# A change to a kernel

A Trainium2 kernel in raw Bass. Each change is traced through the code before it is run; then its result is given, and at the end why.

## The inputs

From the reference program:

~~~python
kernel_name = 'mk_adaln_ffn_d2_seqx_r8_6b408c'
~~~

The reference program's inputs, by name, type and shape:

~~~text
x: float32 [8, 256, 128]
cond_1024: float32 [8, 128]
L0_cond_weight: float32 [128, 128]
L0_ffn_Wqkv: float32 [6, 128, 3072]
L0_ffn_q_scale: float32 [6, 64]
L0_ffn_k_scale: float32 [6, 64]
L0_ffn_Wo: float32 [6, 1024, 128]
L0_ffn_ln_g: float32 [6, 128]
L0_ffn_ln_b: float32 [6, 128]
L0_ffn_W1: float32 [6, 128, 682]
L0_ffn_b1: float32 [6, 682]
L0_ffn_W2: float32 [6, 341, 128]
L0_ffn_b2: float32 [6, 128]
L1_cond_weight: float32 [256, 256]
L1_cond_bias: float32 [256]
L1_ffn_weight: float32 [128, 128]
L1_ffn_bias: float32 [128]
~~~

## The kernel

This version passes the check below. Parts that the changes do not touch are left out, as marked.

~~~python
from contextlib import ExitStack
import numpy as np
import concourse.bass as bass
from concourse import mybir
ALU = mybir.AluOpType
ACT = mybir.ActivationFunctionType
AX = mybir.AxisListType
F32 = mybir.dt.float32
BF16 = mybir.dt.bfloat16
I32 = mybir.dt.int32
P = 128
B, T, D = 8, 256, 128
L = 6
HEADS, DH = 16, 64
INNER = HEADS * DH
W = 32
FF = 341
FB = [(0, 128), (128, 128), (256, 85)]
NG, GB = 2, 4
CH, NC = 64, 4
UT = GB * CH
HP = HEADS // 2
CREDIT = 2
# ... lines 24 to 26 left out
def rope_tables():
    half = np.arange(0, DH, 2, dtype=np.float32)
# ... lines 29 to 34 left out
    scale = (base[None, :] ** power[:, None]).astype(np.float32)
    scale = np.concatenate([scale, scale], -1)
# ... lines 37 to 40 left out
    tabs = tabs.reshape(4, T // W, W, DH).transpose(2, 0, 1, 3)
    return np.ascontiguousarray(np.tile(tabs, (GB, 1, 1, 1))).astype(np.float32)
def window_masks():
    i, j = np.arange(W)[:, None], np.arange(2 * W)[None, :]
    inside = (j >= i) & (j <= i + W)
# ... lines 46 to 52 stand in the diff
            return ctx.enter_context(nc.sbuf_tensor(name, shape, dt))
        def sem(name):
# ... lines 55 to 60 stand in the diff
        edge = sb("edge", [P, NC + 1, B])
        xs = sb("xs", [P, 2, GB, W])
        xs1 = sb("xs1", [P, GB, CH])
        wqkv_s = sb("wqkv_s", [P, 3 * INNER])
        wo_s = sb("wo_s", [P, 8, D])
        w1_s = sb("w1_s", [P, 2 * FF])
        w2_s = sb("w2_s", [P, 3, D])
        small_s = sb("small_s", [P, 9])
# ... lines 69 to 74 left out
        id_b = sb("id_b", [P, P], BF16)
        mean_w = sb("mean_w", [P, P])
        consts = sb("consts", [P, 4])
        warm = sb("warm", [P, 2])
        sq = sb("sq", [P, 2, 1024])
        rot = sb("rot", [P, 2, 1024])
        rot2 = sb("rot2", [P, 2, 1024])
# ... lines 82 to 85 left out
        rn = sb("rn", [P, 4, HEADS])
        qT = sb("qT", [P, 2, HP, GB, W])
        kT = [sb(f"kT{g}", [P, 3, HP, GB, W]) for g in range(NG)]
        v = [sb(f"v{g}", [P, 3, INNER]) for g in range(NG)]
        mx = sb("mx", [P, 2, HEADS])
        sm = sb("sm", [P, 2, HEADS])
        rs = sb("rs", [P, 2, HEADS])
        prob = sb("prob", [P, 2, HEADS, 2 * W])
        probT = sb("probT", [P, 2, 2, HP, 2, W])
        oT = sb("oT", [P, GB, 2, 4, 2, W])
        xc = sb("xc", [P, UT])
        xcs = sb("xcs", [P, UT])
        lv = sb("lv", [P, UT])
        rv = sb("rv", [P, UT])
        xn = sb("xn", [P, UT])
        xg = sb("xg", [P, UT])
        gl = sb("gl", [P, 3, UT])
        hh = sb("hh", [P, 3, UT])
# ... lines 104 to 127 left out
        names = ("xs_ready edge_kept table_ready "
# ... lines 129 to 132 left out
                 "add_K0 add_Q0 add_K1 add_Q1 scaled_K0 scaled_Q0 scaled_K1 scaled_Q1 "
                 "cp_K0 cp_Q0 cp_K1 cp_Q1 cp_V0 cp_V1 "
                 "mm_S0 mm_S1 max0 max1 sub0 sub1 exp0 exp1 sum0 sum1 rec0 rec1 prob0 prob1 probT0 probT1 "
                 "mm_O oT_ready mm_Y x1_ready xs1_body xs1_ready mm_mean xc_ready xcs_ready mm_var lv_ready "
# ... lines 137 to 143 stand in the diff
        loaded = sem("loaded")
        dve_at = sem("dve_at")
        pe_at = sem("pe_at")
        act_at = sem("act_at")
        pool_at = sem("pool_at")
        inp_ready = sem("inp_ready")
        cell_mm = sem("cell_mm")
        gate_ready = sem("gate_ready")
# ... lines 152 to 163 left out
        def unit(l, c, g):
            return l * (NC * NG) + c * NG + g
        def after(n):
            return n + 1 + CREDIT
        def group(buf, g, start):
            return buf[:, GB * g:GB * g + GB, bass.ds(start, CH)]
        def by_seq(ap):
# ... lines 171 to 186 stand in the diff
            for dst, src in ((x0[:], xT), (cnd[:, 0, :], condT), (wc_s[:], w_cond), (base_tab[:], tables),
                             (mask_f[:], masks), (id_f[:], ident),
                             (cellx[:], w_cell[0:P, :]), (cellh[:], w_cell[P:2 * P, :]),
                             (cellb[:], b_cell), (bo_s[:], b_out),
# ... lines 191 to 220 stand in the diff
                sp.dma_start(outT[:, bass.ds(k * (CH * B), CH * B)], fin[:]).then_inc(stored, 16)
            sp.wait_ge(stored, 16 * (NC + 1))
        @block.gpsimd
        def _(pool):
# ... lines 225 to 235 left out
            pool.memset(consts[:, 2:3], 1e-8).then_inc(ready, 1)
            for n in names:
                pool.sem_inc(s[n], CREDIT)
            for g in range(NG):
# ... lines 240 to 266 stand in the diff
            pe.matmul(att[:, 0, 0:B], wc2[:], cnd[:, 2, :], start=True, stop=True).then_inc(pe_at, 1)
            pe.wait_ge(dve_at, 12)
            for b in range(B):
                mm = pe.matmul(pair[:, b // 4, 256 * (b % 4):256 * (b % 4) + 256], wc_s[:], xm[:, b, :],
                               start=(b % 2 == 0), stop=True, skip_group_check=True)
            mm.then_inc(pe_at, 1)
            def project(name, w, col, par, n, waits):
                for q, val in waits:
                    pe.wait_ge(q, val)
                for half in range(2):
                    mm = pe.matmul(pair[:, par, 512 * half:512 * half + 512],
                                   xs[:, w].rearrange("p b i -> p (b i)"),
                                   wqkv_s[:, col + 512 * half:col + 512 * half + 512], start=True, stop=True)
                mm.then_inc(s["mm_" + name], 1)
            def turn(t, par, n, waits):
                pe.wait_ge(s["scaled_" + kq[t]], after(n))
                for q, val in waits:
                    pe.wait_ge(q, val)
                for hp in range(HP):
# ... lines 286 to 371 stand in the diff
                            pe.wait_ge(k_kept[g], 16 * (m + 1))
                        else:
                            pe.wait_ge(s["cp_K1"], after(n))
                            pe.wait_ge(s["cp_Q1"], after(n))
                        for r in range(2):
                            pe.matmul(att[:, 2 * w + r, :], id_b[:],
# ... lines 378 to 394 stand in the diff
            with pe.Fori(0, NC) as k:
                for blk in range(2):
                    pe.wait_ge(gate_ready, k * CH + TB * blk + 1)
                    for half in range(2):
# ... lines 399 to 402 left out
                        mm = pe.matmul(out, cellx[:, D * half:D * half + D],
                                       x[:, :, bass.ds(1 + k * CH + TB * blk, TB)].rearrange("p b t -> p t b"),
                                       start=False, stop=False, skip_group_check=True)
                    for t in range(TB * blk, TB * blk + TB):
# ... lines 407 to 409 left out
                        for half in range(2):
                            col = 16 * (t % TB) + 8 * half
                            mm = pe.matmul(att[:, blk, col:col + B], cellh[:, D * half:D * half + D],
# ... lines 413 to 415 left out
                for j in range(4):
                    mm = pe.transpose(pair[:, 0, P * j:P * j + P],
                                      hist[:, 1 + 16 * j:17 + 16 * j, :].rearrange("p t b -> p (t b)"), id_f[:])
                mm.then_inc(y_tr, 1)
                pe.wait_ge(q_at, QSTEPS * (k + 2))
                for j in range(4):
                    mm = pe.transpose(pair[:, 1, P * j:P * j + P],
                                      qz[:, 4 * j:4 * j + 4, :].rearrange("p k j -> p (k j)"), id_f[:])
                mm.then_inc(xd_tr, 1)
                pe.wait_ge(xd_ready, k + 1)
# ... lines 426 to 431 stand in the diff
            act.activation(cnd[:, 3, :], att[:, 0, 0:B], ACT.Ln, bias=consts[:, 2:3]).then_inc(act_at, 1)
            act.wait_ge(act_at, 2)
            act.activation(cnd[:, 4, :], cnd[:, 3, :], ACT.Exp, scale=-0.5).then_inc(act_at, 1)
            def squares(t, n):
                act.wait_ge(s["mm_" + kq[t]], after(n))
                act.wait_ge(s["ss_" + kq[t - 2]], n + CREDIT if t < 2 else after(n))
                act.activation(sq[:, t % 2, :], pair[:, PAIR_OF[t], :], ACT.Square).then_inc(s["sq_" + kq[t]], 1)
            def norms(t, n):
                act.wait_ge(s["ssc_" + kq[t]], after(n))
                act.activation(lg[:, t, :], ss[:, t, :], ACT.Ln, scale=float(2 ** 20)).then_inc(s["ln_" + kq[t]], 1)
                act.wait_ge(s["ln_" + kq[t]], after(n))
# ... lines 443 to 500 stand in the diff
                for t in range(CH):
                    act.wait_ge(cell_mm, k * CH + t + 1)
                    act.activation(gates[:, t % 2, :], att[:, t // TB, 16 * (t % TB):16 * (t % TB) + 16],
                                   ACT.Tanh).then_inc(gate_ready, 1)
        @block.vector
        def _(dve):
            def same(out, in_):
                return dve.tensor_scalar(out, in_, 1.0, None, ALU.mult)
# ... lines 509 to 557 left out
            def layer_start(l):
                dve.wait_ge(s_w["scales"], 16 * (l + 1))
                for k in range(2):
                    ins = dve.tensor_tensor(
                        tab[:, 2 * k:2 * k + 2].rearrange("p k w d -> p (k w) d"),
                        base_tab[:, 2 * k:2 * k + 2].rearrange("p k w d -> p (k w) d"),
                        sc_s[:, k, :].unsqueeze(1).broadcast_to([P, 2 * (T // W), DH]), ALU.mult)
                ins.then_inc(s["table_ready"], 1)
                dve.wait_ge(s["table_ready"], l + 1 + CREDIT)
            def rope(t, n, c):
                w, kind, buf = t // 2, 2 * (1 - t % 2), t % 2
                src = kv_order(pair[:, PAIR_OF[t], :])
                dve.wait_ge(s["sq_" + kq[t]], after(n))
                dve.wait_ge(s["tr_" + kq[t - 2]], n + CREDIT if t < 2 else after(n))
                def table(j):
                    return tab[:, j, bass.ds(2 * c + w, 1), :].broadcast_to([P, HEADS, DH])
                dve.tensor_tensor(kv_order(rot[:, buf, :]), src, table(kind), ALU.mult)
                dve.tensor_tensor(rot2[:, buf, :].rearrange("p (h q x) -> p h q x", q=2, x=DH // 2)[:, :, ::-1, :],
                                  src.rearrange("p h (q x) -> p h q x", q=2),
                                  table(kind + 1).rearrange("p h (q x) -> p h q x", q=2),
                                  ALU.mult).then_inc(s["rope_" + kq[t]], 1)
                dve.tensor_reduce(ss[:, t, :], kv_order(sq[:, buf, :]), AX.X, ALU.add).then_inc(s["ss_" + kq[t]], 1)
                dve.wait_ge(s["ss_" + kq[t]], after(n))
                dve.tensor_scalar(ss[:, t, :], ss[:, t, :], 1e-24, None, ALU.max).then_inc(s["ssc_" + kq[t]], 1)
            def newton(t, n):
                dve.wait_ge(s["ex_" + kq[t]], after(n))
                dve.tensor_tensor(rr[:, t, :], r0[:, t, :], r0[:, t, :], ALU.mult).then_inc(s["n1_" + kq[t]], 1)
                dve.wait_ge(s["n1_" + kq[t]], after(n))
                dve.scalar_tensor_tensor(rr[:, t, :], rr[:, t, :], -0.5, ss[:, t, :], ALU.mult,
                                         ALU.mult).then_inc(s["n2_" + kq[t]], 1)
# ... lines 588 to 593 stand in the diff
                    tn = unit(tl, tc, tg)
# ... lines 595 to 675 stand in the diff
            link(dve.tensor_scalar(cellh[:, 0:D], cellh[:, 0:D], 0.5, None, ALU.mult))
            link(dve.tensor_scalar(cellb[:, 0:D], cellb[:, 0:D], 1.0, 0.5, ALU.add, ALU.mult))
            assert chain[0] == CELL_AT, chain
# ... lines 679 to 683 left out
            with dve.Fori(0, NC) as k:
# ... lines 685 to 698 left out
                dve.tensor_copy(xdT[:], pair[:, 1, 0:512]).then_inc(xd_ready, 1)
                dve.tensor_copy(hist[:, 0, :], hist[:, CH, :]).then_inc(hist_kept, 1)
                dve.wait_ge(hist_kept, k + 2)
                dve.wait_ge(out_mm, k + 1)
                dve.wait_ge(stored, 16 * (k + 1))
                dve.scalar_tensor_tensor(fin[:].rearrange("p (t b) -> p t b", b=B),
                                         pair[:, 1, 512:1024].rearrange("p (t b) -> p t b", b=B), bo_s[:],
# ... lines 706 to 711 stand in the diff
           L0_ffn_ln_g, L0_ffn_ln_b, L0_ffn_W1, L0_ffn_b1, L0_ffn_W2, L0_ffn_b2, L1_cond_weight,
           L1_cond_bias, L1_ffn_weight, L1_ffn_bias):
    import concourse.bacc as bacc
# ... lines 715 to 717 left out
    wo = a["L0_ffn_Wo"].reshape(L, 4, 4, 2, 32, D).transpose(0, 2, 4, 1, 3, 5).reshape(L, P, 8 * D)
    w2 = np.zeros((L, P, 3, D), f)
    b1 = np.zeros((L, P, 6), f)
    for k, (f0, fn) in enumerate(FB):
        w2[:, 0:fn, k] = a["L0_ffn_W2"][:, f0:f0 + fn]
        for half in range(2):
            b1[:, 0:fn, 3 * half + k] = a["L0_ffn_b1"][:, FF * half + f0:FF * half + f0 + fn]
    smalls = np.concatenate([a["L0_ffn_ln_g"][:, :, None], a["L0_ffn_ln_b"][:, :, None], b1,
# ... lines 726 to 732 stand in the diff
        "ident": np.eye(P, dtype=f),
    }
    nc = bacc.Bacc("TRN2", target_bir_lowering=False, num_devices=1)
# ... lines 736 to 740 left out
    build(nc, outT=outT, **aps)
    r = run_bass_kernel_spmd(nc, [arrays], core_ids=[0])
    return np.ascontiguousarray(r.results[0]["outT"].reshape(D, T, B).transpose(2, 1, 0))
~~~

## The check

Each version is built for the chip and then run in the instruction-level simulator with its race detector on. The run must end, and the outputs must be finite and agree with the reference within bounds. A version can fail by a data race, a semaphore race, a deadlock, NaN or inf, wrong values, a read of memory that it has not written, or a refusal by the build. The simulator fills memory that was never written with NaN and refuses most reads of bytes that still belong to an earlier tile.

## Change 1, to the kernel above

~~~diff
--- before.py
+++ after.py
@@ -46,7 +46,7 @@
     usual = np.where(inside, 0.0, NEG)
     first = np.where(inside & (j >= W), 0.0, NEG)
     return np.ascontiguousarray(np.tile(np.stack([first, usual], 1), (GB, 1, 1))).astype(np.float32)
-def build(nc, xT, condT, w_cond, wqkv, scales, wo, w1, w2, smalls, w_cell, b_cell, w_out, b_out,
+def build(nc, xT, condT, w_cond, wq, wk, wv, scales, wo, w1, w2, smalls, w_cell, b_cell, w_out, b_out,
           tables, masks, ident, outT):
     with ExitStack() as ctx:
         def sb(name, shape, dt=F32):
@@ -55,6 +55,8 @@
             return ctx.enter_context(nc.semaphore(name))
         att = ctx.enter_context(nc.psum_tensor("att", [P, 4, 512], F32))
         pair = ctx.enter_context(nc.psum_tensor("pair", [P, 2, 1024], F32))
+        bank_y, bank_var, bank_mean = pair[:, 1, 0:UT], pair[:, 1, UT:2 * UT], pair[:, 1, 512:512 + UT]
+        bank_h = [pair[:, 1, 512:1024], pair[:, 0, 0:512], pair[:, 0, 512:1024]]
         x0 = sb("x0", [P, B, T])
         x = sb("x", [P, B, T + 1])
         x1 = sb("x1", [P, B, T + 1])
@@ -137,7 +139,7 @@
                  "rv_ready xn_ready xg_ready mm_H glu hid mm_Z x_ready").split()
         s = {n: sem(n) for n in names}
         kq = ["K0", "Q0", "K1", "Q1"]
-        s_w = {n: sem("load_" + n) for n in ("qkv", "rest", "scales")}
+        s_w = {n: sem("load_" + n) for n in ("V", "K", "Q", "rest", "scales")}
         k_kept = [sem(f"k_kept{g}") for g in range(NG)]
         v_kept = [sem(f"v_kept{g}") for g in range(NG)]
         ready = sem("ready")
@@ -171,16 +173,21 @@
             return ap.rearrange("p (b t) -> p b t", b=GB)
         def kv_order(ap):
             return ap.rearrange("p (h x) -> p h x", x=DH)
-        def walk(eng, layer_start, iteration, layer_end):
-            with eng.Fori(0, L) as l:
+        def walk(eng, layer_start, iteration):
+            layer_start(0)
+            iteration((0, 0, 0), None)
+            iteration((0, 0, 1), (0, 0, 0))
+            with eng.Fori(1, NC) as c:
+                iteration((0, c, 0), (0, c - 1, 1))
+                iteration((0, c, 1), (0, c, 0))
+            with eng.Fori(1, L) as l:
                 layer_start(l)
-                iteration((l, 0, 0), None)
-                with eng.Fori(0, NC - 1) as c:
+                iteration((l, 0, 0), (l - 1, NC - 1, 1))
+                iteration((l, 0, 1), (l, 0, 0))
+                with eng.Fori(1, NC) as c:
+                    iteration((l, c, 0), (l, c - 1, 1))
                     iteration((l, c, 1), (l, c, 0))
-                    iteration((l, c + 1, 0), (l, c, 1))
-                iteration((l, NC - 1, 1), (l, NC - 1, 0))
-                layer_end(l)
-                iteration(None, (l, NC - 1, 1))
+            iteration(None, (L - 1, NC - 1, 1))
         block = ctx.enter_context(nc.Block())
         @block.sync
         def _(sp):
@@ -191,30 +198,32 @@
                              (wq_s[:], w_out.rearrange("o (k j) -> o k j", k=4)),
                              (hist[:, 0, :], condT)):
                 sp.dma_start(dst, src).then_inc(loaded, 16)
-            def layer_start(l):
-                n = unit(l, 0, 0)
-                sp.wait_ge(s["mm_V1"], n + CREDIT)
-                sp.wait_ge(s["mm_Q1"], n + CREDIT)
-                sp.dma_start(wqkv_s[:], wqkv[bass.ds(l, 1)].rearrange("a p n -> p (a n)")).then_inc(s_w["qkv"], 16)
-                sp.wait_ge(s["table_ready"], l + CREDIT)
+            def load_part(l, k, name):
+                sp.dma_start(wqkv_s[:, INNER * k:INNER * (k + 1)],
+                             (wq, wk, wv)[k][bass.ds(l, 1)].rearrange("a p n -> p (a n)")).then_inc(s_w[name], 16)
+            def load_scales(l):
                 sp.dma_start(sc_s[:], scales[bass.ds(l, 1)].rearrange("a k d -> a (k d)").partition_broadcast(P)
                              ).then_inc(s_w["scales"], 16)
+            def load_rest(l):
+                for dst, src in ((wo_s, wo), (w1_s, w1), (w2_s, w2), (small_s, smalls)):
+                    sp.dma_start(dst[:], src[bass.ds(l, 1)].rearrange("a p n -> p (a n)")).then_inc(s_w["rest"], 16)
+            load_part(0, 2, "V")
+            load_part(0, 1, "K")
+            load_part(0, 0, "Q")
+            load_scales(0)
+            load_rest(0)
+            with sp.Fori(1, L) as l:
+                n = unit(l, 0, 0)
+                sp.wait_ge(s["table_ready"], l + CREDIT)
+                load_scales(l)
+                sp.wait_ge(s["mm_V1"], n + CREDIT)
+                load_part(l, 2, "V")
+                sp.wait_ge(s["mm_K1"], n + CREDIT)
+                load_part(l, 1, "K")
+                sp.wait_ge(s["mm_Q1"], n + CREDIT)
+                load_part(l, 0, "Q")
                 sp.wait_ge(s["x_ready"], n + CREDIT)
-                sp.dma_start(wo_s[:], wo[bass.ds(l, 1)].rearrange("a p n -> p (a n)")).then_inc(s_w["rest"], 16)
-                sp.dma_start(w1_s[:], w1[bass.ds(l, 1)].rearrange("a p n -> p (a n)")).then_inc(s_w["rest"], 16)
-                sp.dma_start(w2_s[:], w2[bass.ds(l, 1)].rearrange("a p n -> p (a n)")).then_inc(s_w["rest"], 16)
-                sp.dma_start(small_s[:], smalls[bass.ds(l, 1)].rearrange("a p n -> p (a n)")
-                             ).then_inc(s_w["rest"], 16)
-            def iteration(head, tail):
-                if tail:
-                    g = tail[2]
-                    sp.wait_ge(s["mm_O"], after(unit(*tail)))
-                    sp.dma_start(v[g][:, 0, :], v[g][:, 2, :]).then_inc(v_kept[g], 16)
-                if head:
-                    g = head[2]
-                    sp.wait_ge(s["mm_S1"], after(unit(*head)))
-                    sp.dma_start(kT[g][:, 0], kT[g][:, 2]).then_inc(k_kept[g], 16)
-            walk(sp, layer_start, iteration, lambda l: None)
+                load_rest(l)
             sp.sem_inc(stored, 16)
             with sp.Fori(0, NC) as k:
                 sp.wait_ge(fin_ready, k + 1)
@@ -240,27 +249,25 @@
                 pool.sem_inc(k_kept[g], 16)
                 pool.sem_inc(v_kept[g], 16)
             def iteration(head, tail):
+                if tail:
+                    tn = unit(*tail)
+                    pool.wait_ge(s["rec1"], after(tn))
+                    pool.tensor_tensor(prob[:, 1], prob[:, 1],
+                                       rs[:, 1, :].unsqueeze(2).broadcast_to([P, HEADS, 2 * W]),
+                                       ALU.mult).then_inc(s["prob1"], 1)
                 if head:
                     n = unit(*head)
-                    for a, b in ((0, 1), (2, 3)):
-                        for t in (a, b):
-                            buf = t % 2
-                            pool.wait_ge(s["rope_" + kq[t]], after(n))
-                            pool.tensor_tensor(rot[:, buf, :], rot[:, buf, :], rot2[:, buf, :],
-                                               ALU.add).then_inc(s["add_" + kq[t]], 1)
-                        for t in (a, b):
-                            buf = t % 2
-                            pool.wait_ge(s["norm_" + kq[t]], after(n))
-                            pool.wait_ge(s["add_" + kq[t]], after(n))
-                            pool.tensor_tensor(kv_order(rot[:, buf, :]), kv_order(rot[:, buf, :]),
-                                               rn[:, t, :].unsqueeze(2).broadcast_to([P, HEADS, DH]),
-                                               ALU.mult).then_inc(s["scaled_" + kq[t]], 1)
-                    for w in range(2):
-                        pool.wait_ge(s[f"rec{w}"], after(n))
-                        pool.tensor_tensor(prob[:, w], prob[:, w],
-                                           rs[:, w, :].unsqueeze(2).broadcast_to([P, HEADS, 2 * W]),
-                                           ALU.mult).then_inc(s[f"prob{w}"], 1)
-            walk(pool, lambda l: None, iteration, lambda l: None)
+                    for t in range(4):
+                        buf = t % 2
+                        pool.wait_ge(s["rope_" + kq[t]], after(n))
+                        pool.tensor_tensor(rot[:, buf, :], rot[:, buf, :], rot2[:, buf, :],
+                                           ALU.add).then_inc(s["add_" + kq[t]], 1)
+                        pool.wait_ge(s["norm_" + kq[t]], after(n))
+                        pool.wait_ge(s["add_" + kq[t]], after(n))
+                        pool.tensor_tensor(kv_order(rot[:, buf, :]), kv_order(rot[:, buf, :]),
+                                           rn[:, t, :].unsqueeze(2).broadcast_to([P, HEADS, DH]),
+                                           ALU.mult).then_inc(s["scaled_" + kq[t]], 1)
+            walk(pool, lambda l: None, iteration)
         @block.tensor
         def _(pe):
             pe.wait_ge(dve_at, 4)
@@ -286,86 +293,44 @@
                     mm = pe.transpose(pair[:, par, 128 * hp:128 * hp + 128],
                                       rot[:, t % 2, 128 * hp:128 * hp + 128], id_f[:])
                 mm.then_inc(s["tr_" + kq[t]], 1)
-            def attention_out(n):
-                pe.wait_ge(s["probT1"], after(n))
-                pe.wait_ge(s["probT0"], after(n))
-                pe.wait_ge(s["cp_V1"], after(n))
-                pe.wait_ge(s["sub1"], after(n))
             def iteration(head, tail):
+                if tail:
+                    tl, tc, tg = tail
+                    tn = unit(tl, tc, tg)
                 if head:
                     l, c, g = head
                     n = unit(l, c, g)
                     m = l * NC + c
-                    pe.wait_ge(s["xs_ready"], after(n))
-                    pe.wait_ge(s_w["qkv"], 16 * (l + 1))
-                    project("K0", 0, INNER, 0, n, [(s["cp_K1"], n + CREDIT)])
-                    project("Q0", 0, 0, 1, n, [(s["cp_Q1"], n + CREDIT)])
-                if tail:
-                    tl, tc, tg = tail
-                    tn = unit(tl, tc, tg)
-                    tm = tl * NC + tc
-                    attention_out(tn)
-                    pe.wait_ge(v_kept[tg], 16 * (tm + 1))
-                    pe.matmul(att[:, 0, 0:2], id_b[:], id_b[:, 0:2], start=True, stop=True,
-                              skip_group_check=True)
-                    for w in range(2):
-                        for hp in range(HP):
-                            for r in range(2):
-                                q, row = hp // 2, 2 * (hp % 2) + r
-                                h = 2 * hp + r
-                                for half in range(2):
-                                    for b in range(GB):
-                                        mm = pe.matmul(
-                                            att[32 * row:32 * row + 32, b, 64 * (4 * w + q):64 * (4 * w + q) + 64],
-                                            probT[32 * b:32 * b + 32, w, r, hp, half, :],
-                                            v[tg][32 * b:32 * b + 32, w + half, DH * h:DH * h + DH],
-                                            start=(half == 0), stop=(half == 1), skip_group_check=True)
-                    mm.then_inc(s["mm_O"], 1)
-                if head:
-                    project("V0", 0, 2 * INNER, 0, n, [(s["rope_K0"], after(n))])
-                    turn(0, 1, n, [(s["rope_Q0"], after(n))])
-                    project("K1", 1, INNER, 0, n, [(s["cp_V0"], after(n))])
-                if tail:
-                    pe.wait_ge(s["oT_ready"], after(tn))
-                    pe.wait_ge(s_w["rest"], 64 * (tl + 1))
-                    for k in range(8):
-                        mm = pe.matmul(att[:, 0, 0:UT], wo_s[:, k, :],
-                                       oT[:, :, :, k // 2, k % 2, :].rearrange("p b w i -> p (b w) i"),
-                                       start=(k == 0), stop=(k == 7))
-                    mm.then_inc(s["mm_Y"], 1)
-                if head:
-                    turn(1, 1, n, [(s["cp_K0"], after(n))])
-                    project("Q1", 1, 0, 0, n, [(s["rope_K1"], after(n))])
-                if tail:
-                    pe.wait_ge(s["xs1_ready"], after(tn))
-                    pe.matmul(att[:, 1, 0:UT], mean_w[:], xs1[:].rearrange("p b t -> p (b t)"),
-                              start=True, stop=True).then_inc(s["mm_mean"], 1)
-                if head:
-                    project("V1", 1, 2 * INNER, 1, n, [(s["cp_Q0"], after(n))])
-                if tail:
-                    pe.wait_ge(s["xcs_ready"], after(tn))
-                    pe.matmul(att[:, 2, 0:UT], mean_w[:], xcs[:], start=True, stop=True).then_inc(s["mm_var"], 1)
-                if head:
-                    turn(2, 0, n, [(s["rope_Q1"], after(n))])
-                if tail:
-                    pe.wait_ge(s["xg_ready"], after(tn))
-                    for k, (f0, fn) in enumerate(FB):
-                        for half in (1, 0):
-                            mm = pe.matmul(att[0:fn, 1 + k, UT * half:UT * half + UT],
-                                           w1_s[:, FF * half + f0:FF * half + f0 + fn], xg[:],
-                                           start=(half == 1), stop=True, skip_group_check=True)
-                    mm.then_inc(s["mm_H"], 1)
-                if head:
-                    turn(3, 1, n, [(s["cp_V1"], after(n))])
-                if tail:
-                    pe.wait_ge(s["hid"], after(tn))
-                    for k, (f0, fn) in enumerate(FB):
-                        mm = pe.matmul(att[:, 0, 0:UT], w2_s[0:fn, k, :], hh[0:fn, k, :],
-                                       start=(k == 0), stop=(k == 2))
-                    mm.then_inc(s["mm_Z"], 1)
-                if head:
-                    for w in range(2):
-                        pe.wait_ge(s["x_ready"], n + CREDIT)
+                def attention_out(part):
+                    if not tail:
+                        return
+                    w, quarter = part // 4, part % 4
+                    if quarter == 0:
+                        pe.wait_ge(s[f"probT{w}"], after(tn))
+                        if w == 0:
+                            pe.wait_ge(s["cp_V1"], after(tn))
+                            pe.wait_ge(v_kept[tg], 16 * (tl * NC + tc + 1))
+                            pe.wait_ge(s["sub1"], after(tn))
+                        pe.matmul(att[:, 0, 256 * w:256 * w + 2], id_b[:], id_b[:, 0:2], start=True, stop=True,
+                                  skip_group_check=True)
+                    for hp in (2 * quarter, 2 * quarter + 1):
+                        for r in range(2):
+                            q, row = hp // 2, 2 * (hp % 2) + r
+                            h = 2 * hp + r
+                            for half in range(2):
+                                for b in range(GB):
+                                    mm = pe.matmul(
+                                        att[32 * row:32 * row + 32, b, 64 * (4 * w + q):64 * (4 * w + q) + 64],
+                                        probT[32 * b:32 * b + 32, w, r, hp, half, :],
+                                        v[tg][32 * b:32 * b + 32, w + half, DH * h:DH * h + DH],
+                                        start=(half == 0), stop=(half == 1), skip_group_check=True)
+                    if part == 7:
+                        mm.then_inc(s["mm_O"], 1)
+                def scores(w, hps):
+                    if not head:
+                        return
+                    if hps[0] == 0:
+                        pe.wait_ge(s["oT_ready"], n + CREDIT)
                         if w == 0:
                             pe.wait_ge(s["cp_K0"], after(n))
                             pe.wait_ge(s["cp_Q0"], after(n))
@@ -378,17 +343,83 @@
                                       (mask[:, bass.ds(c, 1)] if w == 0 else mask[:, NC - 1:NC]
                                        ).rearrange("p a h j -> p (a h j)"),
                                       start=True, stop=False, skip_group_check=True)
-                        for hp in range(HP):
-                            for b in range(GB):
-                                for r in range(2):
-                                    mm = pe.matmul(
-                                        att[32 * b:32 * b + 32, 2 * w + r, 64 * hp:64 * hp + 64],
-                                        qT[64 * r:64 * r + 64, w, hp, b, :],
-                                        kT[g][64 * r:64 * r + 64, w:w + 2, hp, b, :],
-                                        start=False, stop=True, skip_group_check=True)
+                    for hp in hps:
+                        for b in range(GB):
+                            for r in range(2):
+                                mm = pe.matmul(
+                                    att[32 * b:32 * b + 32, 2 * w + r, 64 * hp:64 * hp + 64],
+                                    qT[64 * r:64 * r + 64, w, hp, b, :],
+                                    kT[g][64 * r:64 * r + 64, w:w + 2, hp, b, :],
+                                    start=False, stop=True, skip_group_check=True)
+                    if hps[-1] == HP - 1:
                         mm.then_inc(s[f"mm_S{w}"], 1)
+                if head:
+                    pe.wait_ge(s["xs_ready"], after(n))
+                    pe.wait_ge(s_w["V"], 16 * (l + 1))
+                    project("V0", 0, 2 * INNER, 0, n, [(s["hid"], n - 1 + CREDIT), (s["cp_Q1"], n + CREDIT)])
+                    project("V1", 1, 2 * INNER, 1, n, [(s["x_ready"], n - 1 + CREDIT)])
+                    project("K0", 0, INNER, 0, n, [(s_w["K"], 16 * (l + 1)), (s["cp_V0"], after(n))])
+                attention_out(0)
+                if head:
+                    project("Q0", 0, 0, 1, n, [(s_w["Q"], 16 * (l + 1)), (s["cp_V1"], after(n))])
+                attention_out(1)
+                attention_out(2)
+                if head:
+                    project("K1", 1, INNER, 0, n, [(s["rope_K0"], after(n))])
+                    turn(0, 1, n, [(s["rope_Q0"], after(n))])
+                attention_out(3)
+                attention_out(4)
+                if head:
+                    turn(1, 1, n, [(s["cp_K0"], after(n))])
+                    project("Q1", 1, 0, 0, n, [(s["rope_K1"], after(n))])
+                attention_out(5)
+                attention_out(6)
+                attention_out(7)
+                if head:
+                    turn(2, 0, n, [(s["rope_Q1"], after(n))])
+                if tail:
+                    if head:
+                        pe.wait_ge(s["cp_Q0"], after(n))
+                    else:
+                        pe.wait_ge(s["x_ready"], tn + CREDIT)
+                    pe.wait_ge(s_w["rest"], 64 * (tl + 1))
+                    pe.wait_ge(s["oT_ready"], after(tn))
+                    for k in range(8):
+                        mm = pe.matmul(bank_y, wo_s[:, k, :],
+                                       oT[:, :, :, k // 2, k % 2, :].rearrange("p b w i -> p (b w) i"),
+                                       start=(k == 0), stop=(k == 7))
+                    mm.then_inc(s["mm_Y"], 1)
+                if head:
+                    turn(3, 0, n, [(s["cp_K1"], after(n))])
+                if tail:
+                    pe.wait_ge(s["xs1_ready"], after(tn))
+                    pe.matmul(bank_mean, mean_w[:], xs1[:].rearrange("p b t -> p (b t)"),
+                              start=True, stop=True).then_inc(s["mm_mean"], 1)
+                scores(0, range(0, HP // 2))
+                if tail:
+                    pe.wait_ge(s["xcs_ready"], after(tn))
+                    pe.matmul(bank_var, mean_w[:], xcs[:], start=True, stop=True,
+                              skip_group_check=True).then_inc(s["mm_var"], 1)
+                scores(0, range(HP // 2, HP))
+                if tail:
+                    if head:
+                        pe.wait_ge(s["cp_Q1"], after(n))
+                    pe.wait_ge(s["xg_ready"], after(tn))
+                    for k, (f0, fn) in enumerate(FB):
+                        for half in (1, 0):
+                            mm = pe.matmul(bank_h[k][0:fn, UT * half:UT * half + UT],
+                                           w1_s[:, FF * half + f0:FF * half + f0 + fn], xg[:],
+                                           start=(half == 1), stop=True, skip_group_check=True)
+                        mm.then_inc(s["mm_H"], 1)
+                scores(1, range(HP))
+                if tail:
+                    pe.wait_ge(s["hid"], after(tn))
+                    for k, (f0, fn) in enumerate(FB):
+                        mm = pe.matmul(bank_y, w2_s[0:fn, k, :], hh[0:fn, k, :],
+                                       start=(k == 0), stop=(k == 2), skip_group_check=True)
+                    mm.then_inc(s["mm_Z"], 1)
             pe.wait_ge(ready, 2)
-            walk(pe, lambda l: None, iteration, lambda l: None)
+            walk(pe, lambda l: None, iteration)
             pe.wait_ge(q_at, QSTEPS)
             pe.transpose(pair[:, 0, 0:P], qz[:, 0:4, :].rearrange("p k j -> p (k j)"), id_f[:]).then_inc(y_tr, 1)
             pe.wait_ge(dve_at, CELL_AT)
@@ -426,6 +457,10 @@
                 pe.matmul(pair[:, 1, 512:1024], wdT[:], xdT[:], start=True, stop=True).then_inc(out_mm, 1)
         @block.scalar
         def _(act):
+            def load_set(number):
+                act.add_instruction(mybir.InstLoadActFuncSet(name=nc.get_next_instruction_name(),
+                                                             act_func_set_id=number))
+            load_set(LN_EXP_SET)
             act.wait_ge(ready, 1)
             act.activation(warm[:, 1:2], warm[:, 0:1], ACT.Ln).then_inc(act_at, 1)
             act.wait_ge(pe_at, 1)
@@ -443,58 +478,63 @@
                 act.activation(r0[:, t, :], lg[:, t, :], ACT.Exp, bias=consts[:, 0:1],
                                scale=-0.5).then_inc(s["ex_" + kq[t]], 1)
             def iteration(head, tail):
+                if tail:
+                    tg, tn = tail[2], unit(*tail)
                 if head:
                     l, c, g = head
                     n = unit(l, c, g)
                     m = l * NC + c
+                    act.wait_ge(s["mm_V0"], after(n))
+                    act.activation(v[g][:, 1, :], pair[:, 0, :], ACT.Copy).then_inc(s["cp_V0"], 1)
+                    act.wait_ge(s["mm_V1"], after(n))
+                    act.wait_ge(v_kept[g], 16 * (m + 1))
+                    act.activation(v[g][:, 2, :], pair[:, 1, :], ACT.Copy).then_inc(s["cp_V1"], 1)
                     squares(0, n)
                     squares(1, n)
                     norms(0, n)
                     norms(1, n)
-                    act.wait_ge(s["mm_V0"], after(n))
-                    act.activation(v[g][:, 1, :], pair[:, 0, :], ACT.Copy).then_inc(s["cp_V0"], 1)
+                    squares(2, n)
                     act.wait_ge(s["tr_K0"], after(n))
                     act.activation(kT[g][:, 1].rearrange("p h b i -> p (h b i)"), pair[:, 1, :],
                                    ACT.Copy).then_inc(s["cp_K0"], 1)
-                    squares(2, n)
+                    norms(2, n)
                     act.wait_ge(s["tr_Q0"], after(n))
                     act.activation(qT[:, 0].rearrange("p h b i -> p (h b i)"), pair[:, 1, :],
                                    ACT.Copy).then_inc(s["cp_Q0"], 1)
                     squares(3, n)
-                    norms(2, n)
-                if tail:
-                    tn = unit(*tail)
-                    act.wait_ge(s["xc_ready"], after(tn))
-                    act.activation(xcs[:], xc[:], ACT.Square).then_inc(s["xcs_ready"], 1)
-                if head:
-                    act.wait_ge(s["mm_V1"], after(n))
-                    act.wait_ge(v_kept[g], 16 * (m + 1))
-                    act.activation(v[g][:, 2, :], pair[:, 1, :], ACT.Copy).then_inc(s["cp_V1"], 1)
                     norms(3, n)
                 if tail:
-                    act.wait_ge(s["mm_var"], after(tn))
-                    act.activation(lv[:], att[:, 2, 0:UT], ACT.Ln, bias=consts[:, 1:2]).then_inc(s["lv_ready"], 1)
-                    act.wait_ge(s["lv_ready"], after(tn))
-                    act.activation(rv[:], lv[:], ACT.Exp, scale=-0.5).then_inc(s["rv_ready"], 1)
+                    act.wait_ge(s["mm_O"], after(tn))
+                    act.dma_start(v[tg][:, 0, :], v[tg][:, 2, :]).then_inc(v_kept[tg], 16)
                 if head:
                     act.wait_ge(s["tr_K1"], after(n))
                     act.wait_ge(k_kept[g], 16 * (m + 1))
                     act.activation(kT[g][:, 2].rearrange("p h b i -> p (h b i)"), pair[:, 0, :],
                                    ACT.Copy).then_inc(s["cp_K1"], 1)
-                if tail:
-                    act.wait_ge(s["mm_H"], after(tn))
+                    act.wait_ge(s["tr_Q1"], after(n))
+                    act.activation(qT[:, 1].rearrange("p h b i -> p (h b i)"), pair[:, 0, :],
+                                   ACT.Copy).then_inc(s["cp_Q1"], 1)
+                if tail:
+                    act.wait_ge(s["xc_ready"], after(tn))
+                    act.activation(xcs[:], xc[:], ACT.Square).then_inc(s["xcs_ready"], 1)
+                    act.wait_ge(s["mm_var"], after(tn))
+                    act.activation(lv[:], bank_var, ACT.Ln, bias=consts[:, 1:2]).then_inc(s["lv_ready"], 1)
+                    act.wait_ge(s["lv_ready"], after(tn))
+                    act.activation(rv[:], lv[:], ACT.Exp, scale=-0.5).then_inc(s["rv_ready"], 1)
+                    load_set(GELU_SET)
                     for k, (f0, fn) in enumerate(FB):
-                        act.activation(gl[0:fn, k, :], att[0:fn, 1 + k, UT:2 * UT], ACT.Gelu,
+                        act.wait_ge(s["mm_H"], 3 * tn + k + 1 + CREDIT)
+                        act.activation(gl[0:fn, k, :], bank_h[k][0:fn, UT:2 * UT], ACT.Gelu,
                                        bias=small_s[0:fn, 5 + k:6 + k]).then_inc(s["glu"], 1)
-                    act.activation(warm[:, 1:2], warm[:, 0:1], ACT.Ln)
-                if head:
-                    act.wait_ge(s["tr_Q1"], after(n))
-                    act.activation(qT[:, 1].rearrange("p h b i -> p (h b i)"), pair[:, 1, :],
-                                   ACT.Copy).then_inc(s["cp_Q1"], 1)
-                    for w in range(2):
-                        act.wait_ge(s[f"sub{w}"], after(n))
-                        act.activation(prob[:, w], prob[:, w], ACT.Exp, scale=8.0).then_inc(s[f"exp{w}"], 1)
-            walk(act, lambda l: None, iteration, lambda l: None)
+                    load_set(LN_EXP_SET)
+                if head:
+                    act.wait_ge(s["sub0"], after(n))
+                    act.activation(prob[:, 0], prob[:, 0], ACT.Exp, scale=8.0).then_inc(s["exp0"], 1)
+                    act.wait_ge(s["mm_S1"], after(n))
+                    act.dma_start(kT[g][:, 0], kT[g][:, 2]).then_inc(k_kept[g], 16)
+                    act.wait_ge(s["sub1"], after(n))
+                    act.activation(prob[:, 1], prob[:, 1], ACT.Exp, scale=8.0).then_inc(s["exp1"], 1)
+            walk(act, lambda l: None, iteration)
             act.wait_ge(ready, 2)
             act.sem_inc(gate_ready, 1)
             with act.Fori(0, NC) as k:
@@ -588,6 +628,34 @@
                 dve.wait_ge(s["n2_" + kq[t]], after(n))
                 dve.scalar_tensor_tensor(rn[:, t, :], rr[:, t, :], 1.5, r0[:, t, :], ALU.add,
                                          ALU.mult).then_inc(s["norm_" + kq[t]], 1)
+            def tokens(c, g, n):
+                dve.wait_ge(s["mm_Q1"], n + CREDIT)
+                dve.wait_ge(s["x_ready"], n - 2 + CREDIT)
+                same(xs[0:64], group(x, g, 1 + c * CH)[0:64].rearrange("p b (w i) -> p w b i", w=2))
+                same(xs[64:P], group(x, g, c * CH)[64:P].rearrange("p b (w i) -> p w b i", w=2))
+                same(edge[64:P, bass.ds(c + 1, 1), GB * g:GB * g + GB],
+                     x[64:P, GB * g:GB * g + GB, bass.ds((c + 1) * CH, 1)].rearrange("p b o -> p o b")).then_inc(s["edge_kept"], 1)
+                dve.wait_ge(s["edge_kept"], after(n))
+                same(xs[64:P, 0, :, 0], edge[64:P, bass.ds(c, 1), GB * g:GB * g + GB].rearrange(
+                    "p o b -> p (o b)")).then_inc(s["xs_ready"], 1)
+            def softmax_start(w, n):
+                scores = att[:, 2 * w:2 * w + 2, :].rearrange("p r (h j) -> p (r h) j", j=2 * W)
+                dve.wait_ge(s[f"mm_S{w}"], after(n))
+                dve.tensor_reduce(mx[:, w, :], scores, AX.X, ALU.max).then_inc(s[f"max{w}"], 1)
+                dve.wait_ge(s[f"max{w}"], after(n))
+                dve.tensor_tensor(prob[:, w], scores,
+                                  mx[:, w, :].unsqueeze(2).broadcast_to([P, HEADS, 2 * W]),
+                                  ALU.subtract).then_inc(s[f"sub{w}"], 1)
+            def softmax_sums(w, n):
+                dve.wait_ge(s[f"exp{w}"], after(n))
+                dve.tensor_reduce(sm[:, w, :], prob[:, w], AX.X, ALU.add).then_inc(s[f"sum{w}"], 1)
+                dve.wait_ge(s[f"sum{w}"], after(n))
+                dve.reciprocal(rs[:, w, :], sm[:, w, :]).then_inc(s[f"rec{w}"], 1)
+            def turn_probs(w, n):
+                dve.wait_ge(s["mm_O"], n + CREDIT)
+                dve.wait_ge(s[f"prob{w}"], after(n))
+                dve.transpose(probT[:, w].rearrange("p r h q i -> p (r h q i)"),
+                              prob[:, w].rearrange("p h j -> p (h j)")).then_inc(s[f"probT{w}"], 1)
             def iteration(head, tail):
                 if tail:
                     tl, tc, tg = tail
@@ -595,81 +663,67 @@
                 if head:
                     l, c, g = head
                     n = unit(l, c, g)
-                    dve.wait_ge(s["mm_V1"], n + CREDIT)
-                    dve.wait_ge(s["x_ready"], n - 1 + CREDIT)
-                    same(xs[0:64], group(x, g, 1 + c * CH)[0:64].rearrange("p b (w i) -> p w b i", w=2))
-                    same(xs[64:P], group(x, g, c * CH)[64:P].rearrange("p b (w i) -> p w b i", w=2))
-                    same(edge[64:P, bass.ds(c + 1, 1), GB * g:GB * g + GB],
-                         x[64:P, GB * g:GB * g + GB, bass.ds((c + 1) * CH, 1)].rearrange("p b o -> p o b")).then_inc(s["edge_kept"], 1)
-                    dve.wait_ge(s["edge_kept"], after(n))
-                    same(xs[64:P, 0, :, 0], edge[64:P, bass.ds(c, 1), GB * g:GB * g + GB].rearrange(
-                        "p o b -> p (o b)")).then_inc(s["xs_ready"], 1)
                     rope(0, n, c)
+                if tail:
+                    turn_probs(1, tn)
+                if head:
                     rope(1, n, c)
-                if tail:
-                    dve.wait_ge(s["mm_O"], tn + CREDIT)
-                    for w in range(2):
-                        dve.wait_ge(s[f"prob{w}"], after(tn))
-                        dve.transpose(probT[:, w].rearrange("p r h q i -> p (r h q i)"),
-                                      prob[:, w].rearrange("p h j -> p (h j)")).then_inc(s[f"probT{w}"], 1)
-                if head:
                     newton(0, n)
                     newton(1, n)
+                    rope(2, n, c)
+                    newton(2, n)
+                    rope(3, n, c)
                 if tail:
                     dve.wait_ge(s["mm_O"], after(tn))
                     for b in range(GB):
                         ins = dve.transpose(oT[:, b].rearrange("p w q e i -> p (w q e i)"), att[:, b, :])
                     ins.then_inc(s["oT_ready"], 1)
                 if head:
-                    rope(2, n, c)
+                    newton(3, n)
                 if tail:
                     dve.wait_ge(s["mm_Y"], after(tn))
-                    dve.tensor_tensor(group(x1, tg, 1 + tc * CH), by_seq(att[:, 0, 0:UT]), group(x, tg, 1 + tc * CH),
-                        ALU.add).then_inc(s["x1_ready"], 1)
+                    dve.tensor_tensor(group(x1, tg, 1 + tc * CH), by_seq(bank_y), group(x, tg, 1 + tc * CH),
+                                      ALU.add).then_inc(s["x1_ready"], 1)
                     dve.wait_ge(s["x1_ready"], after(tn))
                     same(xs1[0:64], group(x1, tg, 1 + tc * CH)[0:64])
                     same(xs1[64:P], group(x1, tg, tc * CH)[64:P]).then_inc(s["xs1_ready"], 1)
-                if head:
-                    rope(3, n, c)
-                if tail:
                     dve.wait_ge(s["mm_mean"], after(tn))
-                    dve.tensor_tensor(xc[:], xs1[:].rearrange("p b t -> p (b t)"), att[:, 1, 0:UT],
+                    dve.tensor_tensor(xc[:], xs1[:].rearrange("p b t -> p (b t)"), bank_mean,
                                       ALU.subtract).then_inc(s["xc_ready"], 1)
-                if head:
-                    newton(2, n)
-                if tail:
                     dve.wait_ge(s["rv_ready"], after(tn))
                     dve.tensor_tensor(xn[:], xc[:], rv[:], ALU.mult).then_inc(s["xn_ready"], 1)
                     dve.wait_ge(s["xn_ready"], after(tn))
                     dve.tensor_scalar(xg[:], xn[:], small_s[:, 0:1], small_s[:, 1:2], ALU.mult,
                                       ALU.add).then_inc(s["xg_ready"], 1)
                 if head:
-                    newton(3, n)
+                    softmax_start(0, n)
                 if tail:
                     for k, (f0, fn) in enumerate(FB):
                         dve.wait_ge(s["glu"], 3 * tn + k + 1 + CREDIT)
-                        ins = dve.scalar_tensor_tensor(hh[0:fn, k, :], att[0:fn, 1 + k, 0:UT],
+                        ins = dve.scalar_tensor_tensor(hh[0:fn, k, :], bank_h[k][0:fn, 0:UT],
                                                        small_s[0:fn, 2 + k:3 + k], gl[0:fn, k, :],
                                                        ALU.add, ALU.mult)
                     ins.then_inc(s["hid"], 1)
+                if head:
+                    if g == 0:
+                        tokens(c, 1, n + 1)
+                    else:
+                        tokens((c + 1) % NC if isinstance(c, int) else dve.snap((c + 1) % NC), 0, n + 1)
+                    softmax_start(1, n)
+                if tail:
                     dve.wait_ge(s["mm_Z"], after(tn))
-                    dve.scalar_tensor_tensor(group(x, tg, 1 + tc * CH), by_seq(att[:, 0, 0:UT]), small_s[:, 8:9], group(x1, tg, 1 + tc * CH),
-                        ALU.add, ALU.add).then_inc(s["x_ready"], 1)
-                if head:
-                    for w in range(2):
-                        scores = att[:, 2 * w:2 * w + 2, :].rearrange("p r (h j) -> p (r h) j", j=2 * W)
-                        dve.wait_ge(s[f"mm_S{w}"], after(n))
-                        dve.tensor_reduce(mx[:, w, :], scores, AX.X, ALU.max).then_inc(s[f"max{w}"], 1)
-                        dve.wait_ge(s[f"max{w}"], after(n))
-                        dve.tensor_tensor(prob[:, w], scores,
-                                          mx[:, w, :].unsqueeze(2).broadcast_to([P, HEADS, 2 * W]),
-                                          ALU.subtract).then_inc(s[f"sub{w}"], 1)
-                    for w in range(2):
-                        dve.wait_ge(s[f"exp{w}"], after(n))
-                        dve.tensor_reduce(sm[:, w, :], prob[:, w], AX.X, ALU.add).then_inc(s[f"sum{w}"], 1)
-                        dve.wait_ge(s[f"sum{w}"], after(n))
-                        dve.reciprocal(rs[:, w, :], sm[:, w, :]).then_inc(s[f"rec{w}"], 1)
-            walk(dve, layer_start, iteration, lambda l: None)
+                    dve.scalar_tensor_tensor(group(x, tg, 1 + tc * CH), by_seq(bank_y), small_s[:, 8:9],
+                                             group(x1, tg, 1 + tc * CH), ALU.add, ALU.add).then_inc(s["x_ready"], 1)
+                if head:
+                    softmax_sums(0, n)
+                    dve.wait_ge(s["rec0"], after(n))
+                    dve.tensor_tensor(prob[:, 0], prob[:, 0],
+                                      rs[:, 0, :].unsqueeze(2).broadcast_to([P, HEADS, 2 * W]),
+                                      ALU.mult).then_inc(s["prob0"], 1)
+                    softmax_sums(1, n)
+                    turn_probs(0, n)
+            tokens(0, 0, 0)
+            walk(dve, layer_start, iteration)
             dve.wait_ge(s["x_ready"], after(L * NC * NG - 1))
             link(dve.tensor_tensor(x[:, :, 1:T + 1], x[:, :, 1:T + 1], x0[:], ALU.add))
             link(dve.tensor_scalar(cellx[:, 0:D], cellx[:, 0:D], 0.5, None, ALU.mult))
@@ -706,6 +760,8 @@
                                          x[:, :, bass.ds(1 + k * CH, CH)].rearrange("p b t -> p t b"),
                                          ALU.add, ALU.add).then_inc(fin_ready, 1)
 QSTEPS = 14
+LN_EXP_SET = 6
+GELU_SET = 10
 CELL_AT = 28
 PAIR_OF = (0, 1, 0, 0)
 def kernel(x, cond_1024, L0_cond_weight, L0_ffn_Wqkv, L0_ffn_q_scale, L0_ffn_k_scale, L0_ffn_Wo,
@@ -726,7 +782,8 @@
                              a["L0_ffn_b2"][:, :, None]], 2)
     ins = {
         "xT": a["x"].transpose(2, 0, 1), "condT": a["cond_1024"].T, "w_cond": a["L0_cond_weight"],
-        "wqkv": a["L0_ffn_Wqkv"], "scales": np.stack([a["L0_ffn_q_scale"], a["L0_ffn_k_scale"]], 1),
+        "wq": a["L0_ffn_Wqkv"][:, :, 0:INNER], "wk": a["L0_ffn_Wqkv"][:, :, INNER:2 * INNER],
+        "wv": a["L0_ffn_Wqkv"][:, :, 2 * INNER:], "scales": np.stack([a["L0_ffn_q_scale"], a["L0_ffn_k_scale"]], 1),
         "wo": wo, "w1": a["L0_ffn_W1"], "w2": w2.reshape(L, P, 3 * D), "smalls": smalls,
         "w_cell": a["L1_cond_weight"], "b_cell": a["L1_cond_bias"][None, :], "w_out": a["L1_ffn_weight"],
         "b_out": a["L1_ffn_bias"][:, None], "tables": rope_tables(), "masks": window_masks(),
~~~

### Trace

1. The hunks.
- `build` and host side: `wqkv` is split into `wq, wk, wv`; `s_w` gets V, K, Q.
- PSUM aliases: `bank_y` = pair[:,1,0:256], `bank_var` = pair[:,1,256:512], `bank_mean` = pair[:,1,512:768], `bank_h` = pair[:,1,512:1024], pair[:,0,0:512], pair[:,0,512:1024].
- `walk`: layer 0 is peeled, and the tail of a layer's last unit runs beside the next layer's first head.
- SP: loads per part; the `v`/`kT` keep-copies leave SP.
- Pool: `prob1` scaling moves to the tail; `prob0` leaves.
- PE: new order V0, V1, K0, Q0, K1, Q1; `attention_out` in 8 parts; `mm_H` rises three times per unit.
- ACT: `load_set`, the keep-copy DMAs, reordered copies.
- DVE: `tokens` is prefetched one unit ahead; `prob0` is scaled here.

2. Numbering. `after(n)` = n+3 means unit n done; n+CREDIT means unit n-1 done; n-1+CREDIT unit n-2; n-2+CREDIT unit n-3. Iteration n has head n and tail n-1.

3. `tokens` runs for unit 0 before the walk, then once per head: units 1 to 48. `edge_kept` reaches `after(n)` each time. Can `xs` be overwritten under a projection? `tokens(.., n+1)` waits `mm_Q1 >= n+1+CREDIT`, unit n done; Q1 is the last projection, and the tensor engine page of the Trainium skill states that matmuls start and end in program order. Closed.

4. Does `tokens` read final `x`? Unit u reads the columns written by unit u-8 and one edge column. Column c*CH of group g was rewritten by the tail of unit u-2, in iteration u-1, after `tokens(u)` is issued there; `xs[64:P,0,:,0]` is replaced from `edge` anyway. The later write of `x` waits `mm_Z`. For u = 8 (layer 1, c = 0, g = 0) unit 0 is needed, and the wait `x_ready >= 6+2` covers units up to 5. `edge[c+1]` takes column (c+1)*CH, also from unit u-8. The values are those of the previous layer.

5. The unordered-looking pair on DVE: `same(xs[64:P], group(x, g, c*CH))` in `tokens(n+1)` reads column c*CH, which the `x_ready` instruction of tail n-1 (same group, chunk c-1, last column 1+(c-1)*64+63 = c*64) then writes. Between them stands `dve.wait_ge(s["edge_kept"], after(n))`, raised by a later DVE instruction, and the VectorE queue is strict FIFO. That wait orders it.

6. pair[:,0] through iteration n. V0 waits `hid` of unit n-2 (last reader of `bank_h[1:]`; each Gelu is behind `glu`) and `cp_Q1` of n-1. K0 waits `cp_V0`; K1 waits `rope_K0`, which waits `sq_K0`. Q1 waits `rope_K1`; turn 2 waits `rope_Q1`; turn 3 waits `cp_K1`; H waits `cp_Q1`. Every write has its reader closed.

7. pair[:,1]. V1 waits `x_ready` of n-2 (reader of `bank_y`) and follows the `hid` wait. Q0 waits `cp_V1`; turn 0 `rope_Q0`; turn 1 `cp_K0`; Y `cp_Q0`. `bank_mean` lies in the other bank; H into it waits `xg_ready`, behind `xc_ready`. `bank_var` shares a bank with `bank_y`: its matmul waits `xcs_ready`, behind `xs1_ready` and `x1_ready`, so DVE has left the bank. Z waits `hid`, behind `rv_ready` and `lv_ready`. `start=True` clears bits only of finished groups. In iteration 0 the tail is absent, and the same head waits hold.

8. `att`. O part 0 waits `sub1` of tn, behind `sub0` on DVE. `scores` waits `oT_ready >= n+CREDIT`, unit n-1. Scores w=1 write banks 2 and 3 while DVE reads banks 0 and 1. In O, each group's `start=(half == 0)` clears bank and quadrant bits, and its half 1 follows before another group in that bank and quadrant; projections in between touch `pair` only.

9. `prob` and `probT`. `sub0` of n overwrites prob[:,0] after `mm_S0`, behind O of n-1, behind `probT0`. `turn_probs(0,n)` waits `mm_O` of n-1; `turn_probs(1,tn)` waits `mm_O` of tn-1 and pool's `prob1`. `rs[:,1]` is rewritten only after that transpose. Closed by those waits.

10. `v`. Slot 1 is written after `mm_V0` of n. Its earlier reader is O of unit n-2, in iteration n-1, earlier on PE. Slot 2 waits `v_kept >= 16*(m+1)`: m = 0 meets the seed 16, m = 1 needs the copy of unit n-2. One DMA per group is in flight, since the next waits on `mm_O` two units later. O of tn waits the same count. `kT` follows the pattern with `mm_S1` and `k_kept`; the scores' `k_kept` wait is printed under w == 0.

11. Deadlock trial, iteration n. Pool: `add_K0`, then `norm_K0`. DVE: rope 0, `turn_probs(1)` (pool's `prob1` comes first), rope 1 needs `sq_Q0`, which needs Q0 after O part 0; part 0 needs `probT0`, made at the end of iteration n-1. newton 0 and 1 follow. K1, `sq_K1`, rope 2 waits `tr_K0`: turn 0 needs `scaled_K0`, available. ACT `cp_K0`, norms 2, turn 1, Q1, rope 3, `mm_O`, oT, newton 3. ACT reaches `cp_K1` after turn 2; Y, turn 3, `cp_Q1`, then `xcs`. DVE makes `xc`, `xg`, then `softmax_start(0)` after `mm_S0`, which precedes H. `mm_H >= 3*tn+k+3` matches three increments per unit. `tokens`, `sub1`, `x_ready`, `exp0`, `exp1` all follow. No cycle.

12. Layer boundary. SP loads scales after `table_ready` of l-1, V after `mm_V1` of n-1, K, Q likewise, and the rest after `x_ready` of n-1, which falls at the end of iteration n; head n does not need it, and tail n waits `64*(tl+1)`. At tail n-1, `rest >= 64*l` cannot be overtaken, since the new loads come after its `x_ready`. DVE and ACT reads of `small_s` sit behind `mm_Y`. `layer_start(l)` rewrites `tab`, read by ropes of n-1, behind the `ss` self-wait. Last iteration: Y waits `x_ready` of tn-1 in place of `cp_Q0`.

13. After the walk. `tokens(0,0,48)` waits `mm_Q1 >= 50`, reached by unit 47. The last keep-copy DMAs are never awaited; the earlier SP version did not await them either, and whether left-out lines alias them is not visible.

14. The build. `load_set` adds a raw `InstLoadActFuncSet` with ids 6 and 10. The scalar page of the Trainium skill says that table loads are placed by the back end and that a missing function gives garbage without a fault; which sets carry ids 6 and 10 the Trainium skill does not say. `dve.snap((c + 1) % NC)` on a loop value and the larger peeled code depend on unseen builder behaviour. `act.dma_start` is a legal HWDGE issue. DVE instructions keep one PSUM input.

15. Weighing. No printed line shows an unordered access, a miscount or a cycle. The riskiest new access is `bank_var` sharing a bank with `bank_y`, closed by `pe.wait_ge(s["xcs_ready"], after(tn))`; next is the `x` column of step 5. The residual risk is the raw table load and the snap at build. The forecast is a pass.

Verdict before the run: it passes the check (chance of passing: 62 in 100).

### Result

The version failed with a semaphore race.

~~~text
SemaphoreRace: The program ends on core 0 but no engine of the core is ordered after these semaphore increments. Wait for each on core 0 before the program ends (a plain Pool drain also waits for Pool's own DMAs):
  semaphore $203 k_kept0: Activation (I-5495) (incremented it to 400)
  semaphore $204 k_kept1: Activation (I-5569) (incremented it to 400)
  semaphore $205 v_kept0: Activation (I-5538) (incremented it to 400)
  semaphore $206 v_kept1: Activation (I-5577) (incremented it to 400)
~~~

## Trying a fix

Step 13 names the fault: the last keep-copy DMAs, now issued by Activation, are never awaited. Each of `k_kept0`, `k_kept1`, `v_kept0` and `v_kept1` counts the seed 16 plus 24 copies, 400 in all; printed waits stop at 384. Activation must wait for 400 on each.

~~~diff
--- before.py
+++ after.py
@@ -536,4 +536,7 @@
                     act.activation(prob[:, 1], prob[:, 1], ACT.Exp, scale=8.0).then_inc(s["exp1"], 1)
             walk(act, lambda l: None, iteration)
+            for g in range(NG):
+                act.wait_ge(k_kept[g], 16 * (L * NC + 1))
+                act.wait_ge(v_kept[g], 16 * (L * NC + 1))
             act.wait_ge(ready, 2)
             act.sem_inc(gate_ready, 1)
~~~

Each wait counts every increment of its semaphore, 16 * (6 * 4 + 1) = 400, so Activation ends ordered after all four reported copies. The copies are issued before the waits and need nothing that Activation does later, so no cycle arises. The message shows that all four counts reach 400. The remaining risk is a fault in the output values, such as from the raw table loads, that the race report came before. Chance of passing: 90 in 100.

The patched version passed the check.

The pass confirms that waits for 400 on the four semaphores satisfy the check and that no second fault was hidden there; the patched version was not run on a chip. The patch cures the fault. It gives up the overlap of the last copies with Activation's later work. "Activation must wait for 400 on each" is too narrow: the message asks only that an engine of the core be ordered after them. The same four waits could also stand later in Activation's program, or on another engine such as SP at its end; neither was run.

## Why change 1 failed

The rule comes from the message: some engine of the core has to be ordered after every DMA's semaphore increment before the program ends.

In the passing kernel SP issued the keep-copies, then the stores of `fin`, and ended on `sp.wait_ge(stored, 16 * (NC + 1))`. That final wait, behind later DMAs on the same queue, likely covered them (not tested by a run). After the move, no printed DMA from Activation follows the final `v_kept1` copy, and no printed line waits for 400 on any of the four semaphores.

The repair waits for the full count, which the Trainium skill's "DMA: Bandwidth & Descriptors" gives as proof that the data has landed. No printed line reads slot 0 after the last copies.

The trace in hindsight. Step 13 stood on the fault and let it go: "The last keep-copy DMAs are never awaited; the earlier SP version did not await them either". It asked only whether other lines reuse the bytes, and took the earlier version's pass to carry over to a different issuing engine. It did not compare what follows the copies on each queue: on SP, later stores and a closing wait on `stored`; on Activation, no later DMA, but the rest of the tail, `act.wait_ge(ready, 2)` and the gate loop.

Step 10 ran `v_kept` for m = 0 and m = 1 only. The last trip, m = 23, set against the final value, would have shown an increment with no wait after it. Step 15 then summed up wrongly: it left the unawaited copies out of the residual risk, which it put in the raw table load and the snap alone. The table loads and `dve.snap` doubted in step 14 stay in the patched version, which passed.

To carry over. When a DMA moves to another issuing engine, compare its semaphore's final value with the highest wait on it, and list what followed it on the old queue. If no engine is ordered after the last increment, the checker refuses the program at its end.
